# A change to a kernel

A Trainium2 kernel in raw Bass. Each change is traced through the code before it is run; then its result is given, and at the end why.

## The inputs

From the reference program:

~~~python
kernel_name = 'mk_xattn_ffn_d1_seqx_r8_4cdfe2'
~~~

The reference program's inputs, by name, type and shape:

~~~text
x: float32 [8, 128, 128]
ctx_1024: float32 [8, 128, 128]
L0_xattn_igate_w: float32 [8, 384]
L0_xattn_igate_b: float32 [8]
L0_xattn_fgate_w: float32 [8, 384]
L0_xattn_fgate_b: float32 [8]
L0_xattn_ln_scale: float32 [128]
L0_ffn_expert_tokens: float32 [8, 128]
L0_ffn_W1: float32 [8, 128, 512]
L0_ffn_b1: float32 [8, 512]
L0_ffn_W2: float32 [8, 512, 512]
L0_ffn_b2: float32 [8, 512]
L0_ffn_W3: float32 [8, 512, 128]
L0_ffn_b3: float32 [8, 128]
~~~

## The kernel

This version passes the check below. Parts that the changes do not touch are left out, as marked.

~~~python
from collections import namedtuple
from contextlib import ExitStack
import numpy as np
import concourse.bass as bass
from concourse import mybir
F32 = mybir.dt.float32
F32R = mybir.dt.float32r
BF16 = mybir.dt.bfloat16
F16 = mybir.dt.float16
I32 = mybir.dt.int32
U32 = mybir.dt.uint32
ALU = mybir.AluOpType
ACT = mybir.ActivationFunctionType
AX = mybir.AxisListType
B, S, D = 8, 128, 128
NH = 8
DH = D // NH
BH = B * NH
NE = 8
HID = 512
MC = HID // 128
# ... lines 22 to 26 left out
MAIN = 304
# ... lines 28 to 31 left out
REST = RC * 128
WARM = {"inputs": 10, "queries": 2, "gate scans": 3, "gate maxima": 5, "gate rows": 12}
PAD = 3 * 128
WIDE = 6
WIDE_SCORES = 64
LN_ORDER = ((0, 0), (1, 0), (0, 1), (1, 1), (0, 2), (1, 2), (0, 3), (1, 3))
ROUND = 1.5 * 2.0 ** 23
NC = NE * CHUNKS
# ... lines 40 to 43 left out
def build(nc, x, ctx, ctxT, gates_in, biases, lns, et, W, out):
    es = ExitStack()
    with es:
        def sb(name, shape, dt=F32):
            return es.enter_context(nc.sbuf_tensor(name, shape, dt))
        def sem(name):
            return es.enter_context(nc.semaphore(name))
        xnd = nc.dram_tensor("xn_rows", (T + PAD, D), F32, kind="Internal").ap()
# ... lines 52 to 54 left out
        identf = sb("identf", [128, 128])
        identb = sb("identb", [128, 128], BF16)
        negb = sb("negb", [128, 128], BF16)
        trib = sb("trib", [128, 128], BF16)
        onesb = sb("onesb", [128, 128], BF16)
# ... lines 60 to 66 stand in the diff
        zrow = sb("zrow", [128, D])
        ones64 = sb("ones64", [BH, S])
        onecol = sb("onecol", [128, 1])
        gwb = sb("gwb", [128, 49])
        ets = sb("ets", [NE, 2, D])
        etsum = sb("etsum", [NE, 2])
        sx = sb("sx", [128, B, NE])
# ... lines 74 to 76 left out
        smt = sb("smt", [128, 72 + 2 * NE])
        gwt, gbias = gwb[:, 0:48], gwb[:, 48:49]
        lnsb = sb("lnsb", [128, D])
# ... lines 80 to 103 left out
        def at(name, shape, dt=F32):
            return attn.enter_context(nc.sbuf_tensor(name, shape, dt))
        xs = at("xs", [128, B, D])
        cs_in = at("cs_in", [128, B, D])
        qn = at("qn", [128, B, D])
        qT = at("qT", [128, B, S])
        cT = at("cT", [128, B, S])
        v1_rows = at("v1", [128, (B * NH + WIDE - 1) * (DH + 1)])
        st1 = at("st1", [128, B, 6])
        mv1 = at("mv1", [128, B, 2])
        ln1 = at("ln1", [128, B])
        rs1 = at("rs1", [128, B])
        emT = at("emT", [128, BH])
        emTe = at("emTe", [128, BH])
        em = at("em", [BH, S])
        um = at("um", [128, S])
        parts = at("parts", [128, 3, S], BF16)
# ... lines 121 to 127 stand in the diff
        den2 = at("den2", [128, 2, 2, NH])
        den = at("den", [128, 2, 2, NH])
        rden = at("rden", [128, 2, 2, NH])
        gates = ExitStack()
        def gt(name, shape, dt=F32):
            return gates.enter_context(nc.sbuf_tensor(name, shape, dt))
        fgt = gt("fgt", [BH, S])
        nabs = gt("nabs", [BH, S])
        expn = gt("expn", [BH, S])
        logf = gt("logf", [BH, S])
        lsum = gt("lsum", [BH, S])
        cm = gt("cm", [BH, S])
# ... lines 140 to 142 left out
        hn = qT[:, 0:4, :].rearrange("p (a i) d -> p a i d", i=2)
        hl = qT[:, 4:8, :].rearrange("p (a i) d -> p a i d", i=2)
        mark = ExitStack()
        wq = mark.enter_context(nc.sbuf_tensor("wq", [128, B * (BH * 2 + NH)], F32))
        mark.close()
        st2 = at("st2", [128, 2, 2, 6])
        mv2 = at("mv2", [128, B, 2])
        ln2 = at("ln2", [128, B])
        rs2 = at("rs2", [128, B])
        x2 = cs_in
        st3 = at("st3", [128, 2, 2, 6])
        mv3 = at("mv3", [128, B, 2])
        ln3 = at("ln3", [128, B])
        rs3 = at("rs3", [128, B])
        xn = qn
# ... lines 158 to 163 stand in the diff
        oha = dec_flat[:, 4 * MAIN:4 * MAIN + B * NC].bitcast(F16).rearrange("p (n c) -> p n c", c=NC)
        attn.close()
        whi.append(sb("whi1", [128, WCOLS], F32R))
        wlo.append(sb("wlo1", [128, WCOLS], F32R))
        xg = sb("xg", [128, 2, 3, D])
        xhi = sb("xhi", [128, MAIN], F32R)
        xlo = sb("xlo", [128, MAIN], F32R)
        g1 = sb("g1", [128, MC, MAIN])
        g1h = sb("g1h", [128, MC, MAIN], F32R)
        g1l = sb("g1l", [128, MC, MAIN], F32R)
        g2 = sb("g2", [128, MC, MAIN])
        g2h = sb("g2h", [128, MC, MAIN], F32R)
# ... lines 176 to 182 stand in the diff
        qT_ps qT_done wq_zero wpad_done v1_done gates_ps
# ... lines 184 to 190 stand in the diff
        g1l_done g1h_act g2h_act l2_ps gelu2_done g2h_done g2l_done l3_ps yT_done y_ps ys_done added
        r_turn r_whi r_wlo r_ids r_bias r_gathered r_xT r_xhi r_xlo r_l1 r_gelu1 r_g1h r_g1l
        r_l2 r_gelu2 r_g2h r_g2l r_l3 r_yT r_y r_ys r_added
        """.split()
# ... lines 195 to 199 left out
        def padded(w):
            return w[:].rearrange("p (b c) -> p b c", c=BH * 2 + NH)[:, :, 0:2 * BH]\
                .rearrange("p b (g c) -> p b g c", c=BH)[:, :, :, 0:NH]
        def gate_part(src, c):
            return src.rearrange("p (g h c) -> p g h c", g=2, c=3)[:, :, :, c]\
                .unsqueeze(1).to_broadcast([128, B, 2, NH])
        def wcol(w, p, layer, k, m):
            width = D if layer == 3 else HID
            c = LAYER[layer].start + k * width + m * 128
            return w[p][:, c:c + 128]
# ... lines 210 to 219 stand in the diff
            return misc if j < B // 2 - 2 else bank[1 if j == B // 2 - 2 else 0]
        def y_bank(e, c):
            return bank[6] if e < NE - 1 else bank[c]
        def rank_cols(j, n=1):
            home = misc if j < 2 else bank[4]
# ... lines 225 to 231 stand in the diff
            return bank[6] if e == 1 else bank[5]
        block = es.enter_context(nc.Block())
        @block.sync
        def _(sp):
            half = B // 2
            sp.dma_start(xs[:, 0:half, :], x[:, 0:half, :]).then_inc(x_in[0], 16)
            for i in range(2):
                rows = slice(i * half, (i + 1) * half)
                sp.dma_start(cT[:, rows, :], ctxT[:, rows, :]).then_inc(ctxT_in[i], 16)
# ... lines 241 to 243 left out
            for e in range(NE):
                if e == 1:
                    sp.wait_ge(s.rh_zero, 4)
                    for q in range(3):
                        sp.wait_ge(s.part_done, q + 1)
                        sp.dma_start(RH[3 * NH + q:3 * NH + q + 1, :, :], parts[BH:128, q, :]).then_inc(s.max_in, 16)
                    sp.wait_ge(s.lt_ones, 1)
                    for b in range(1, B):
                        sp.dma_start(LT[0:3 * NH, b, :], parts[NH * b:NH * b + NH, :, :]).then_inc(s.lt1_in if b == 1 else s.lt_in, 16)
# ... lines 253 to 260 left out
            for j in range(B // 2):
                pair = slice(2 * j, 2 * j + 2)
                sp.wait_ge(s.x2_done, 2 * j + 2)
                sp.dma_start(out_v[:, pair, :], x2[:, pair, :]).then_inc(s.x2_out, 16)
                if j < B // 2 - 1:
                    sp.wait_ge(s.xn_done, 2 * j + 2)
# ... lines 267 to 273 left out
        def _(pool):
            g = nc.gpsimd
            g.memset(onesb[:], 1.0).then_inc(s.ones_done, 1)
            g.memset(identf[:], 0.0).then_inc(s.const_zero, 1)
# ... lines 278 to 280 left out
            g.affine_select(out=identf[:], in_=identf[:], compare_op=ALU.not_equal, fill=1.0, base=0,
                            pattern=[[-1, 128]], channel_multiplier=1).then_inc(s.const_done, 1)
            g.affine_select(out=delta[:], in_=delta[:], compare_op=ALU.is_ge, fill=0.0, base=0,
                            pattern=[[-3, NH]], channel_multiplier=1).then_inc(s.const_done, 1)
            g.memset(wq[:], 0.0).then_inc(s.wq_zero, 1)
            g.memset(wc[:], 0.0).then_inc(s.wq_zero, 1)
            g.memset(hmask[:], 0.25).then_inc(s.const_zero, 1)
            g.memset(onecol[:], 1.0).then_inc(s.const_zero, 1)
            g.memset(ones64[:], 1.0).then_inc(s.const_zero, 1)
            g.memset(identb[:], 0.0).then_inc(s.const_zero, 1)
            g.memset(negb[:], NEG).then_inc(s.const_zero, 1)
            pool.wait_ge(s.const_done, 2)
            g.affine_select(out=delta[:], in_=delta[:], compare_op=ALU.is_ge, fill=0.0, base=2,
                            pattern=[[3, NH]], channel_multiplier=-1).then_inc(s.delta_done, 1)
            pool.wait_ge(s.const_zero, 8)
            g.affine_select(out=hmask[:], in_=hmask[:], compare_op=ALU.is_ge, fill=0.0, base=0,
                            pattern=[[-DH, NH]], channel_multiplier=1).then_inc(s.const_done, 1)
            pool.wait_ge(s.gw_in, 16)
            pool.wait_ge(s.wq_zero, 2)
            for gg in range(2):
                g.tensor_tensor(padded(wc)[:, :, gg, :], gate_part(gwt, 1)[:, :, gg, :], gate_part(gwt, 2)[:, :, gg, :],
                                ALU.add).then_inc(s.wpad_done, 1)
            pool.wait_ge(s.const_done, 3)
# ... lines 304 to 310 stand in the diff
                            pattern=[[-1, 128]], channel_multiplier=1).then_inc(s.const_done, 1)
            pool.wait_ge(s.qn_done, B)
            for i in range(4):
                g.memset(RH[:, 2 * NH * i:2 * NH * (i + 1), :].bitcast(F32), 0.0).then_inc(s.rh_zero, 1)
            g.memset(LT[:].bitcast(F32), 0.0).then_inc(s.const_zero, 1)
            pool.wait_ge(s.const_zero, 9)
            g.memset(LT[0:3 * NH + 3, :, :], 1.0).then_inc(s.lt_ones, 1)
            g.memset(v1[:, :, :, DH:DH + 1], 1.0).then_inc(s.v1_done, 1)
            g.memset(v1_rows[:, B * NH * (DH + 1):], 0.0).then_inc(s.v1_done, 1)
            pool.wait_ge(s.ctx_in, 16)
            for i in range(2):
                g.tensor_copy(v1[:, 4 * i:4 * i + 4, :, 0:DH],
                              cs_in[:, 4 * i:4 * i + 4, :].rearrange("p b (h c) -> p b h c", c=DH)).then_inc(s.v1_done, 1)
# ... lines 324 to 326 left out
            g.affine_select(out=trib[:], in_=trib[:], compare_op=ALU.is_gt, fill=0.0, base=0,
                            pattern=[[1, 128]], channel_multiplier=-1).then_inc(s.const_done, 1)
            g.iota(places[:], pattern=[[1, MAIN]], base=1, channel_multiplier=0,
# ... lines 330 to 337 left out
                   allow_small_or_imprecise_dtypes=True).then_inc(s.iota_done, 1)
            def norm2(j):
                pool.wait_ge(s.rs3_done, j + 1)
# ... lines 341 to 346 stand in the diff
                pool.wait_ge(s.selv_done, b // 2 + 1)
                g.tensor_scalar(chosen(0, b), places[:], selv[:, 0, b:b + 1], None, ALU.is_equal).then_inc(s.sel0_pool, 1)
            def onehots(b):
                pool.wait_ge(s.listing_pool, 12)
                for n in range(2):
                    g.tensor_scalar(ohb[:, 2 * b + n, :], iotab[:], rf[:, b, n:n + 1], None, ALU.is_equal)\
                        .then_inc(s.onehots_pool, 1)
                    g.tensor_scalar(oha[:, 2 * b + n, :], iotab[:, 0:NC], cf[:, b, n:n + 1], tokval[:, b:b + 1],
                                    ALU.is_equal, ALU.mult).then_inc(s.onehots_pool, 1)
            def place_tokens(step):
                if step == 0:
                    pool.wait_ge(s.rank_kept, 1)
# ... lines 359 to 361 left out
                    g.tensor_tensor(beyond[:, 0], beyond[:, 0], rank_sb[:], ALU.add).then_inc(s.listing_pool, 1)
# ... lines 363 to 369 left out
                else:
# ... lines 371 to 377 left out
                    g.tensor_tensor(sl[:, 0:4, :], placed[:, 0, :, :, 0], placed[:, 0, :, :, 1], ALU.add)\
                        .then_inc(s.listing_pool, 1)
                    pool.wait_ge(s.listing_pool, 8)
                    g.tensor_scalar(slf[:, 0:4, :], sl[:, 0:4, :], 1.0 / 128, -63.5 / 128, ALU.mult, ALU.add)\
                        .then_inc(s.listing_pool, 1)
                    pool.wait_ge(s.listing_pool, 9)
                    g.tensor_scalar(cf[:, 0:4, :], slf[:, 0:4, :], ROUND, -ROUND, ALU.add, ALU.add)\
                        .then_inc(s.listing_pool, 1)
                    pool.wait_ge(s.listing_pool, 10)
                    g.tensor_scalar(minus_row[:], cf[:, 0:4, :], -128.0, None, ALU.mult).then_inc(s.listing_pool, 1)
# ... lines 388 to 395 stand in the diff
            choose_rows(3)
            norm2(2)
            choose_rows(4)
# ... lines 399 to 412 left out
            def scatter(e):
                pool.wait_ge(s.ys_done, e + 1)
                if e >= 1:
                    pool.wait_ge(s.added, 48 * e)
                for c in range(3):
                    if e == NE - 1 and c >= 1:
                        pool.wait_ge(s.ys_done, e + 1 + c)
# ... lines 420 to 464 left out
        def _(act):
# ... lines 466 to 469 left out
            act.dma_start(lnsb[:], lns.partition_broadcast(128)).then_inc(s.lns_in, 16)
            act.dma_start(smt[:, 16:88], biases).then_inc(s.biases_in, 16)
# ... lines 472 to 476 left out
            def select_heads(b):
                act.wait_ge(s.rh_zero, b // 2 + 1)
                a.activation(RH[0:3 * NH, NH * b:NH * b + NH, :], delta[:].unsqueeze(2).to_broadcast([3 * NH, NH, S]),
                             ACT.Copy).then_inc(s.rh_done, 1)
            def rsqrt1(i):
                half = slice(4 * i, 4 * i + 4)
                act.wait_ge(s.mv1_done, 4 * i + 4)
                a.activation(ln1[:, half], mv1[:, half, 1], ACT.Ln, bias=epscol[:]).then_inc(s.ln1_done, 1)
                act.wait_ge(s.ln1_done, i + 1)
                a.activation(rs1[:, half], ln1[:, half], ACT.Exp, scale=-0.5).then_inc(s.rs1_done, 1)
            act.wait_ge(s.const_zero, 2)
            rsqrt1(0)
# ... lines 489 to 498 stand in the diff
            a.activation(smt[:, 0:16], misc[:, 200:216], ACT.Copy).then_inc(s.ett_done, 1)
            act.wait_ge(s.nabs_done, 2)
            a.activation(expn[:], nabs[:], ACT.Exp).then_inc(s.softplus_done, 1)
            act.wait_ge(s.softplus_done, 1)
            a.activation(nabs[:], expn[:], ACT.Ln, bias=onecol[0:BH, :]).then_inc(s.softplus_done, 1)
# ... lines 504 to 506 left out
            a.activation(em[:], mld[:], ACT.Exp, scale=-1.0).then_inc(s.em_done, 1)
            a.activation(std1[:], ln1[:], ACT.Exp, scale=0.5).then_inc(s.std1_done, 1)
            act.wait_ge(s.part_done, 3)
            act.wait_ge(s.lt_ones, 1)
            act.dma_start(LT[0:3 * NH, 0, :], parts[0:NH, :, :]).then_inc(s.lt0_in, 16)
            for b in range(1, 3):
                select_heads(b)
            act.wait_ge(s.emT_ps, 1)
            a.activation(emT[:], misc[:, 0:BH], ACT.Copy).then_inc(s.emT_done, 1)
            def weights_hi(e, layer, pieces=range(MC)):
# ... lines 517 to 522 left out
                for a_ in [c.start + HID * k for k in (pieces if layer == 2 else (0,))]:
                    a.activation(whi[e % 2][:, a_:a_ + HID], wraw[:, e, a_:a_ + HID], ACT.Copy).then_inc(done, 1)
            def decay(b):
                if b >= 2:
                    act.wait_ge(s.pv_ps, b - 1)
# ... lines 528 to 534 stand in the diff
                    .then_inc(s.hT_done, 1)
            def rsqrt(n, j, ready):
                act.wait_ge(ready, 2 * j + 2)
                pair = slice(2 * j, 2 * j + 2)
                mv, ln, rs, done = ((mv2, ln2, rs2, s.rs2_done), (mv3, ln3, rs3, s.rs3_done))[n]
                a.activation(ln[:, pair], mv[:, pair, 1], ACT.Ln, bias=epscol[:]).then_inc(s.ln_done, 1)
                act.wait_ge(s.ln_done, LN_ORDER.index((n, j)) + 1)
# ... lines 542 to 548 stand in the diff
                a.activation(chosen(1, b), chosen(1, b), ACT.Relu, bias=1.0, scale=-1.0).then_inc(s.sel1_act, 1)
            NP = B // 2
            weights_hi(0, 1)
            weights_hi(0, 2, [0])
            for j in range(NP):
# ... lines 554 to 556 left out
                elif j == 1:
                    select_heads(4)
                elif j == 2:
# ... lines 560 to 562 left out
                if j == NP - 1:
                    act.wait_ge(s.rank_ps, 2)
                    a.activation(rank_sb[:].rearrange("p b e -> p (b e)"), rank_cols(0, 2), ACT.Copy).then_inc(s.rank_kept, 1)
# ... lines 566 to 585 left out
            def gelu(e, layer, ms=range(MC)):
                psd, done, split, high, dst, dsth, col = (
# ... lines 588 to 663 left out
        def _(dve):
# ... lines 665 to 681 left out
            for n in range(2):
# ... lines 683 to 686 left out
                v.tensor_reduce(etsum[:, n:n + 1], ets[:, n, :], axis=AX.X, op=ALU.add).then_inc(s.et_done, 1)
                dve.wait_ge(s.et_done, 3 * n + 1)
                v.scalar_tensor_tensor(out=ets[:, n, :], in0=etsum[:, n:n + 1].to_broadcast([NE, D]), scalar=-1.0 / D,
                                       in1=ets[:, n, :], op0=ALU.mult, op1=ALU.add).then_inc(s.et_done, 1)
            dve.wait_ge(s.hpick_done, 1)
            dve.wait_ge(s.qT_done, 2)
            def masked_queries(h):
                v.tensor_scalar(qm[:, h, 4:8, :], bank[4][:].rearrange("p (b t) -> p b t", t=S), hpick[:, h:h + 1], None,
                                ALU.mult).then_inc(s.qm_dve, 1)
            masked_queries(0)
            dve.wait_ge(s.gates_ps, 1)
            v.tensor_scalar(fgt[:], pv_bank[0][BH:128, 0:S], gbias[BH:128, :], None, ALU.add).then_inc(s.nabs_done, 1)
# ... lines 699 to 707 left out
            v.tensor_tensor_scan(lsum[:], ones64[:], logf[:], 0.0, ALU.mult, ALU.add).then_inc(s.scan_done, 1)
            dve.wait_ge(s.scan_done, 1)
            v.scalar_tensor_tensor(out=um[0:BH, :], in0=pv_bank[0][0:BH, 0:S], scalar=gbias[0:BH, :], in1=lsum[:],
                                   op0=ALU.add, op1=ALU.subtract).then_inc(s.scan_done, 1)
            dve.wait_ge(s.scan_done, 2)
            v.tensor_tensor_scan(cm[:], um[0:BH, :], um[0:BH, :], -3e38, ALU.max, ALU.max).then_inc(s.scan_done, 1)
            dve.wait_ge(s.scan_done, 3)
            v.tensor_scalar(um[BH:128, :], cm[:], -1.0, None, ALU.mult).then_inc(s.um_done, 1)
            v.tensor_tensor(mld[:], cm[:], lsum[:], ALU.add).then_inc(s.mld_done, 1)
            dve.wait_ge(s.um_done, 1)
            v.tensor_copy(parts[:, 0, :], um[:]).then_inc(s.part_done, 1)
            dve.wait_ge(s.part_done, 1)
            v.tensor_tensor(um1[:], um[:], parts[:, 0, :], ALU.subtract).then_inc(s.um_done, 1)
            dve.wait_ge(s.um_done, 2)
# ... lines 722 to 729 stand in the diff
                            std1[:].unsqueeze(2).to_broadcast([128, B, NE]), ALU.mult).then_inc(s.sx_done, 1)
            dve.wait_ge(s.emT_done, 1)
            v.tensor_scalar_add(emTe[:], emT[:], EPS_NORMALIZER).then_inc(s.emTe_done, 1)
            dve.wait_ge(s.iota_done, 5)
            dve.wait_ge(s.emTe_done, 1)
            def weigh(b):
# ... lines 736 to 744 stand in the diff
                for k in pieces:
                    dve.wait_ge(hi, n * e + k + 1)
                    c = slice(LAYER[layer].start + k * HID, LAYER[layer].start + (k + 1) * HID)
                    v.tensor_tensor(wlo[e % 2][:, c], wraw[:, e, c], whi[e % 2][:, c].bitcast(F32), ALU.subtract)\
                        .then_inc(lo, 1)
            def normalise(j):
                p = j % 2
                pv = pv_bank[p][:, 0:2 * NH * (DH + 1)].rearrange("p (i h c) -> p i h c", i=2, c=DH + 1)
                floor = emTe[:, 2 * NH * j:2 * NH * (j + 1)].rearrange("p (i h) -> p i h", h=NH)
                dve.wait_ge(s.pv_ps, 2 * j + 2)
                v.scalar_tensor_tensor(out=den1[:, p, :, :], in0=pv[:, :, :, DH], scalar=EPS_NORMALIZER, in1=floor,
                                       op0=ALU.add, op1=ALU.max).then_inc(s.den_done, 1)
# ... lines 757 to 763 left out
                v.tensor_tensor(hn[:, p, :, :].rearrange("p i (h c) -> p (i h) c", c=DH),
                                pv.rearrange("p i h c -> p (i h) c")[:, :, 0:DH],
                                rden[:, p, :, :].rearrange("p i h -> p (i h)").unsqueeze(2)
                                .to_broadcast([128, 2 * NH, DH]), ALU.mult).then_inc(s.hn_done, 1)
                dve.wait_ge(s.hn_done, j + 1)
                for i in range(2):
                    v.bn_stats(st2[:, p, i, :], hn[:, p, i, :]).then_inc(s.st2_done, 1)
# ... lines 771 to 776 stand in the diff
                                           in1=lnsb[:], op0=ALU.subtract, op1=ALU.mult).then_inc(s.hl_done, 1)
            def rows_wanted(r):
                if r == 1:
                    rk = rank_sb[:, 2:4, :]
                    dve.wait_ge(s.rank_kept, 1)
# ... lines 782 to 784 left out
                v.scalar_tensor_tensor(out=selv[:, :, 2 * r:2 * r + 2].rearrange("p x b -> p b x"), in0=rk[:, :, 0:2], scalar=1.0,
                                       in1=maskb[:, 2 * r:2 * r + 2, 0:2], op0=ALU.add, op1=ALU.mult).then_inc(s.selv_done, 1)
# ... lines 787 to 789 left out
            def place_tokens():
                quad = slice(4, 8)
                rk = rank_cols(2, 2).rearrange("p (i e) -> p i e", e=NE)
                dve.wait_ge(s.rank_ps, NP)
                v.tensor_scalar(beyond[:, 1], rk, float(MAIN), float(GAP), ALU.is_ge, ALU.mult).then_inc(s.listing_done, 1)
                dve.wait_ge(s.listing_done, 1)
                v.tensor_tensor(beyond[:, 1], beyond[:, 1], rk, ALU.add).then_inc(s.listing_done, 1)
# ... lines 797 to 800 left out
                v.tensor_tensor(placed[:, 1], ohk[:, quad, :, :], place[:, 1].unsqueeze(2).to_broadcast([128, 4, 2, NE]),
                                ALU.mult).then_inc(s.listing_done, 1)
                dve.wait_ge(s.listing_done, 4)
                v.tensor_reduce(sl[:, quad, :], placed[:, 1], axis=AX.X, op=ALU.add).then_inc(s.listing_done, 1)
# ... lines 805 to 857 left out
            NP = B // 2
# ... lines 859 to 891 left out
            def read_lists():
                lists = lists_bank[:, 0:NC]
                dve.wait_ge(s.lists_ps, 1)
                v.scalar_tensor_tensor(out=padterm[:], in0=lists, scalar=0.0, in1=padval[:].rearrange("p a c -> p (a c)"),
                                       op0=ALU.is_equal, op1=ALU.mult).then_inc(s.padterm_done, 1)
# ... lines 897 to 899 left out
            def low_x(e):
                dve.wait_ge(s.xhi_done, e + 1)
                v.tensor_tensor(xlo[:], x_bank(e)[:, 0:MAIN], xhi[:].bitcast(F32), ALU.subtract).then_inc(s.xlo_done, 1)
            def split_g(e, layer, ms):
# ... lines 904 to 908 left out
                for m in ms:
# ... lines 910 to 923 left out
                    v.tensor_tensor(gl[:, m, :], g[:, m, :], gh[:, m, :].bitcast(F32), ALU.subtract).then_inc(ld, 1)
            def rows_y(e):
                if e >= 2:
                    dve.wait_ge(s.added, 48 * (e - 1))
                if e == NE - 1:
                    for c in range(3):
                        dve.wait_ge(s.y_ps, e + 1 + c)
                        v.tensor_copy(ys[:, e % 2, c, :], y_bank(e, c)[:, 128 * c:128 * c + D]).then_inc(s.ys_done, 1)
                    return
                dve.wait_ge(s.y_ps, e + 1)
                v.tensor_copy(ys[:, e % 2, :, :], bank[6][:, 0:384].rearrange("p (c d) -> p c d", d=D)).then_inc(s.ys_done, 1)
            low_x(0)
            for b in range(4, B):
                choose_rows(1, b)
# ... lines 938 to 968 left out
            with dve.If(most > MAIN):
                with dve.Fori(0, NE) as e:
                    for c in range(STEPS):
# ... lines 972 to 976 left out
                        v.tensor_copy(rbias[:, 2 * MC:2 * MC + 1], smt[:, bass.ds(16 + 2 * NE * MC + e, 1)]).then_inc(s.r_bias, 1)
                        v.tensor_copy(rids[:], ids[:, bass.ds(CHUNKS * e + 3 + RC * c, RC)]).then_inc(s.r_ids, 1)
                        dve.wait_ge(s.r_xT, n)
                        v.tensor_copy(xhi[:, 0:REST], bank[5][:, 0:REST]).then_inc(s.r_xhi, 1)
# ... lines 981 to 983 left out
                        for gd, hd, ld, gt, gh, gl in ((s.r_gelu1, s.r_g1h, s.r_g1l, g1, g1h, g1l),
# ... lines 985 to 988 left out
                            v.tensor_tensor(gl[:, :, 0:REST], gt[:, :, 0:REST], gh[:, :, 0:REST].bitcast(F32),
                                            ALU.subtract).then_inc(ld, 1)
                        dve.wait_ge(s.r_l3, n)
                        dve.wait_ge(s.r_bias, n)
                        v.tensor_scalar(yT[:, 0:REST], bank[4][:, 0:REST], rbias[:, 2 * MC:2 * MC + 1], 0.5,
                                        ALU.add, ALU.mult).then_inc(s.r_yT, 1)
                        dve.wait_ge(s.r_y, n)
                        v.tensor_copy(ys[:, 0, 0:RC, :], bank[6][:, 0:REST].rearrange("p (c d) -> p c d", d=D))\
                            .then_inc(s.r_ys, 1)
        @block.tensor
        def _(pe):
            t = nc.tensor
            def keep_warm(n, scratch=bank[2]):
                for _ in range(n):
                    t.matmul(scratch[:], onesb[:], onesb[:].unsqueeze(1).to_broadcast([128, 4, 128]), start=True, stop=True)
            pe.wait_ge(s.ones_done, 1)
            keep_warm(WARM["inputs"], bank[6])
            pe.wait_ge(s.const_done, 1)
            def gate_logits(w, src, b):
                return t.matmul(pv_bank[0][:, 0:S], w[:, 2 * BH * b:2 * BH * (b + 1)], src[:, b, :],
                                start=(w is wc and b == 0), stop=(w is wq and b == B - 1))
            pe.wait_ge(s.wpad_done, 4)
            for i in range(2):
                pe.wait_ge(ctxT_in[i], 16)
                for b in range(4 * i, 4 * i + 4):
                    gate_logits(wc, cT, b)
            keep_warm(WARM["queries"])
# ... lines 1016 to 1022 stand in the diff
                if b % 4 == 0:
                    pe.wait_ge(s.qT_done, b // 4 + 1)
                last = gate_logits(wq, qT, b)
            last.then_inc(s.gates_ps, 1)
            pe.wait_ge(s.et_done, 5)
            for n in range(2):
                t.transpose(misc[:, 200 + NE * n:200 + NE * n + NE], ets[:, n, :], identf[0:NE, 0:NE]).then_inc(s.ett_ps, 1)
            def scores_x():
                pe.wait_ge(s.ett_done, 1)
                for b in range(B):
# ... lines 1033 to 1079 stand in the diff
                    pe.wait_ge(s.emT_done, 1)
                elif j == 1:
                    pe.wait_ge(s.sum_done, 2)
                    pe.wait_ge(s.selv_done, 1)
                else:
                    pe.wait_ge(s.cw_done, 2 * B - 2 if j == NP - 2 else 2 * B)
                for i in range(2):
                    last = t.transpose(score_bank(j)[:, i * S:(i + 1) * S], hn[:, j % 2, i, :], identf[:])
                last.then_inc(s.hT_ps, 1)
            def scores(j):
                pe.wait_ge(s.biases_in, 16)
                pe.wait_ge(s.hT_done, j + 1)
                for i in range(2):
                    last = t.matmul(score_bank(j)[:, 256 + 8 * i:256 + 8 * i + WIDE_SCORES], hT[:, i, :], smt[:, 8:8 + WIDE_SCORES],
                                    start=True, stop=True)
# ... lines 1095 to 1101 stand in the diff
                    pe.wait_ge(s.selv_done, 3)
                rk = rank_cols(j)
                if j < 2:
                    pe.wait_ge(s.sum_done, 2 * j + 2)
                pe.wait_ge(s.mask_done, 2 * max(j, 1))
                for b in range(2 * j):
                    t.matmul(rk.rearrange("p (i e) -> p i e", e=NE), onesb[:], maskb[:, b, :].unsqueeze(1).to_broadcast([128, 2, NE]),
# ... lines 1109 to 1112 left out
            def counts():
                pe.wait_ge(s.rank_kept, 1)
                t.matmul(misc[:, 384:384 + B * NE], onesb[:], maskb[:].rearrange("p b e -> p (b e)"), start=True, stop=True)\
                    .then_inc(s.rank_ps, 1)
            def gather_rows(x, b):
# ... lines 1118 to 1123 left out
                if b == 0:
                    pe.wait_ge(s.hn_done, NP - 1 + x)
                if b < B - 2:
                    pe.wait_ge(s.xn_done, b + 1)
                else:
                    pe.wait_ge(s.xn_last, b - B + 3)
                last = t.matmul(x_bank(x)[:, 0:MAIN], xn[:, b, :], chosen(x, b), start=(b == 0), stop=(b == B - 1))
                if b == B - 1:
                    last.then_inc(s.xT_ps, 1)
            def lists(b):
# ... lines 1134 to 1138 left out
                    pe.wait_ge(s.onehots_dve, 4 * (b - 4) + 4)
                for n in range(2 * b, 2 * b + 2):
                    last = t.matmul(lists_bank[:, 0:NC], ohb[:, n, :], oha[:, n, :],
                                    start=(n == 0), stop=(n == 2 * B - 1))
# ... lines 1143 to 1170 stand in the diff
            h_transpose(NP - 1)
            gather_rows(0, 2)
            gather_rows(0, 3)
            scores(NP - 1)
# ... lines 1175 to 1178 left out
            ranks(NP - 1)
# ... lines 1180 to 1182 left out
            def x_transpose(e):
                pe.wait_ge(gathered[e % 2], 48 * (e // 2))
                pe.wait_ge(s.xlo_done, e)
                for c in range(3):
                    n = min(128, MAIN - 128 * c)
                    last = t.transpose(bank[5][:, 128 * c:128 * c + n], xg[0:n, e % 2, c, :], identf[0:n, 0:n])
                last.then_inc(s.xT_ps, 1)
            def product(dst, e, layer, m, ks, ahi, alo, ready=None, k0=0):
                p = e % 2
                n = 3 * k0
                for k in range(k0, ks):
                    if ready is not None:
                        ready(k)
                    for w, act_ in ((whi, ahi), (wlo, ahi), (whi, alo)):
                        last = t.matmul(dst, wcol(w, p, layer, k, m), act_(k), start=(n == 0), stop=(n == 3 * (1 if layer == 1 else MC) - 1))
# ... lines 1198 to 1219 left out
            def layer3(e):
# ... lines 1221 to 1225 left out
                if e == NE - 1:
                    for n, (lo, hi) in enumerate(LAST):
                        dst = last_bank[n][:, lo:hi]
                        for k0, k1 in ((0, MC - 2), (MC - 2, MC)):
                            def ready_part(k):
                                pe.wait_ge(s.g2l_done, MC * e + k + 1 + (n if k == MC - 1 else 0))
                            last = product(dst, e, 3, 0, k1, lambda k: g2h[:, k, lo:hi], lambda k: g2l[:, k, lo:hi],
# ... lines 1233 to 1240 left out
            def y_transpose(e, chunks=range(3)):
# ... lines 1242 to 1244 left out
                for c in chunks:
# ... lines 1246 to 1248 left out
                    last = t.transpose(y_bank(e, c)[0:n, 128 * c:128 * c + D], yT[:, 128 * c:128 * c + n], identf[:])
# ... lines 1250 to 1265 left out
            with pe.If(most > MAIN):
                with pe.Fori(0, NE) as e:
                    for c in range(STEPS):
                        n = STEPS * e + c + 1
                        pe.wait_ge(s.r_gathered, 16 * RC * n)
                        for j in range(RC):
                            last = t.transpose(bank[5][:, 128 * j:128 * j + 128], xg[:, 0, j, :], identf[:])
# ... lines 1273 to 1276 left out
                        for m in range(MC):
                            last = product(bank[m][:, 0:REST], 0, 1, m, 1, lambda k: xhi[:, 0:REST], lambda k: xlo[:, 0:REST])
                        last.then_inc(s.r_l1, 1)
                        pe.wait_ge(s.r_g1l, n)
                        for m in range(MC):
                            last = product(bank[m][:, 0:REST], 0, 2, m, MC, lambda k: g1h[:, k, 0:REST],
# ... lines 1283 to 1288 left out
                        for j in range(RC):
                            last = t.transpose(bank[6][:, 128 * j:128 * j + D], yT[:, 128 * j:128 * j + 128], identf[:])
# ... lines 1291 to 1320 left out
~~~

## The check

Each version is built for the chip and then run in the instruction-level simulator with its race detector on. The run must end, and the outputs must be finite and agree with the reference within bounds. A version can fail by a data race, a semaphore race, a deadlock, NaN or inf, wrong values, a read of memory that it has not written, or a refusal by the build. The simulator fills memory that was never written with NaN and refuses most reads of bytes that still belong to an earlier tile.

## Change 1, to the kernel above

~~~diff
--- before.py
+++ after.py
@@ -60,7 +60,7 @@
         places = sb("places", [128, MAIN])
         iotab = sb("iotab", [128, 128], F16)
         hmask = sb("hmask", [128, NH])
-        hpick = sb("hpick", [128, NH // 2])
+        hpick = sb("hpick", [128, 2])
         tokval = sb("tokval", [128, B])
         padval = sb("padval", [128, NC // 3, 3])
         ebase = sb("ebase", [128, NE])
@@ -121,7 +121,7 @@
         LT = at("LT", [128, B, S], BF16)
         RH = at("RH", [128, BH, S], BF16)
         delta = at("delta", [3 * NH, NH])
-        qm = at("qm", [128, NH // 2, B, S])
+        qm = at("qm", [128, 2, B, S])
         dec = at("dec", [128, 2, NH, S])
         cw = dec
         den1 = at("den1", [128, 2, 2, NH])
@@ -158,6 +158,7 @@
         hT = at("hT", [128, 2, S])
         v1 = v1_rows[:, 0:B * NH * (DH + 1)].rearrange("p (b h c) -> p b h c", h=NH, c=DH + 1)
         qm_flat = qm[:].rearrange("p h b t -> p (h b t)")
+        rh_flat = RH[:].rearrange("p h t -> p (h t)").bitcast(F32)
         dec_flat = dec[:].rearrange("p i h t -> p (i h t)")
         wc = dec_flat[:, 0:B * (BH * 2 + NH)]
         ohb = at("ohb", [128, 2 * B, 128], F16)
@@ -176,7 +177,8 @@
         g2l = sb("g2l", [128, MC, MAIN], F32R)
         yT = sb("yT", [128, MAIN])
         ys = sb("ys", [128, 2, 3, D])
-        bank = [es.enter_context(nc.psum_tensor(f"bank{i}", [128, 512], F32)) for i in range(8)]
+        psum = es.enter_context(nc.psum_tensor("psum", [128, 8 * 512], F32))
+        bank = [psum[:, 512 * i:512 * (i + 1)] for i in range(8)]
         names = """
         gw_in x_in0 x_in1 ctxT_in0 ctxT_in1 ctx_in et_in lns_in biases_in w_in0 w_in1 w_in2 w_in3 w_in4 w_in5 w_in6 w_in7
         ones_done const_zero const_done iota_done ln1_done rs1_done std1_done st1_done mv1_done qn_done b3h_done et_done ett_ps ett_done sx_ps sx_done
@@ -184,7 +186,7 @@
         nabs_done softplus_done logf_done scan_done mld_done um_done em_done
         part_done emT_ps max_in lt0_in lt1_in lt_in emT_done emTe_done delta_done rh_done lt_ones
         hpick_done rh_zero qm_act qm_dve qk_ps arg_ps dec_done cw_done pv_ps den_done hn_done st2_done mv2_done
-        ln_done rs2_done hl_done x2_done st3_done mv3_done rs3_done xn_done xn_last hT_ps hT_done score_ps sum_done
+        ln_done rs2_done centred_done hl_done x2_done st3_done mv3_done rs3_done xn_done xn_last hT_ps hT_done score_ps sum_done
         top_done topi_done mask_done rank_ps selv_done sel_abs sel1_act sel0_pool sel_dve rank_kept listing_pool listing_done
         rf_done onehots_pool onehots_dve lists_ps padterm_done ids_done cnt_done cnti_done
         xn_out x2_out gathered0 gathered1 whi1_done whi2_done whi3_done wlo1_done wlo2_done wlo3_done xT_ps xhi_done xlo_done l1_ps gelu1_done g1h_done
@@ -210,10 +212,11 @@
         def most_tokens(engine):
             engine.wait_ge(s.cnti_done, 1)
             return engine.value_load(cnti[0:1, 0:1], min_val=0, max_val=T)
-        def qk_bank(b, half):
-            return bank[(2 * b + half) % 3]
-        arg_bank = bank[3:5]
+        qk_banks = psum[:, 0:4 * 512].rearrange("p (r c) -> p r c", c=512)[:, :, 0:2 * S]
+        qT_bank = bank[3:5]
         pv_bank = bank[5:7]
+        def arg_bank(b, half):
+            return bank[6] if (b, half) == (0, 1) else bank[4]
         misc = bank[7]
         lists_bank = bank[5]
         def score_bank(j):
@@ -225,7 +228,7 @@
             return home[:, 352 + 2 * NE * (j % 2):352 + 2 * NE * (j % 2 + n)]
         def chosen(x, b):
             if b < B - 2:
-                return qm_flat[:, MAIN * (6 * x + b):MAIN * (6 * x + b + 1)]
+                return (qm_flat, rh_flat)[x][:, MAIN * b:MAIN * (b + 1)]
             return dec_flat[:, MAIN * (2 * x + b - 6):MAIN * (2 * x + b - 5)]
         last_bank = bank[4:6]
         def x_bank(e):
@@ -304,7 +307,9 @@
             g.affine_select(out=hmask[:], in_=hmask[:], compare_op=ALU.is_ge, fill=0.0, base=DH - 1,
                             pattern=[[DH, NH]], channel_multiplier=-1).then_inc(s.const_done, 1)
             pool.wait_ge(s.const_done, 4)
-            g.tensor_tensor(hpick[:], hmask[:, 0:NH // 2], hmask[:, NH // 2:NH], ALU.add).then_inc(s.hpick_done, 1)
+            g.tensor_tensor(hmask[:, 0:4], hmask[:, 0:4], hmask[:, 4:8], ALU.add).then_inc(s.const_done, 1)
+            pool.wait_ge(s.const_done, 5)
+            g.tensor_tensor(hpick[:], hmask[:, 0:2], hmask[:, 2:4], ALU.add).then_inc(s.hpick_done, 1)
             g.affine_select(out=identb[:], in_=identb[:], compare_op=ALU.not_equal, fill=1.0, base=0,
                             pattern=[[-1, 128]], channel_multiplier=1).then_inc(s.const_done, 1)
             g.affine_select(out=negb[:], in_=negb[:], compare_op=ALU.is_gt, fill=0.0, base=0,
@@ -341,6 +346,15 @@
                 for b in (2 * j, 2 * j + 1):
                     g.tensor_scalar(xn[:, b, :], x2[:, b, :], mv3[:, b, 0:1], rs3[:, b:b + 1], ALU.subtract, ALU.mult)\
                         .then_inc(s.xn_done, 1)
+            def scaled(j):
+                pool.wait_ge(s.mv2_done, 2 * j + 2)
+                pool.wait_ge(s.lns_in, 16)
+                for i in range(2):
+                    g.tensor_scalar(hl[:, j % 2, i, :], hn[:, j % 2, i, :], mv2[:, 2 * j + i, 0:1], None, ALU.subtract)\
+                        .then_inc(s.centred_done, 1)
+                for i in range(2):
+                    pool.wait_ge(s.centred_done, 2 * j + i + 1)
+                    g.tensor_tensor(hl[:, j % 2, i, :], hl[:, j % 2, i, :], lnsb[:], ALU.mult).then_inc(s.hl_done, 1)
             def choose_rows(b):
                 if b == 0:
                     pool.wait_ge(s.qk_ps, 2 * B)
@@ -388,8 +402,11 @@
                     pool.wait_ge(s.listing_pool, 11)
                     g.tensor_tensor(rf[:, 0:4, :], minus_row[:], sl[:, 0:4, :], ALU.add).then_inc(s.listing_pool, 1)
             NP = B // 2
+            scaled(0)
             norm2(0)
+            scaled(1)
             norm2(1)
+            scaled(2)
             choose_rows(0)
             choose_rows(1)
             choose_rows(2)
@@ -489,10 +506,10 @@
             rsqrt1(1)
             for i in range(2):
                 act.wait_ge(s.qT_ps, 4 * i + 4)
-                a.activation(qT[:, 4 * i:4 * i + 4, :], arg_bank[i][:].rearrange("p (b t) -> p b t", t=S), ACT.Copy)\
+                a.activation(qT[:, 4 * i:4 * i + 4, :], qT_bank[i][:].rearrange("p (b t) -> p b t", t=S), ACT.Copy)\
                     .then_inc(s.qT_done, 1)
             act.wait_ge(s.hpick_done, 1)
-            for h in range(NH // 2):
+            for h in range(2):
                 a.activation(qm[:, h, 0:4, :], bank[3][:].rearrange("p (b t) -> p b t", t=S), ACT.Copy,
                              scale=hpick[:, h:h + 1]).then_inc(s.qm_act, 1)
             act.wait_ge(s.ett_ps, 2)
@@ -528,7 +545,7 @@
                 for half in range(2):
                     act.wait_ge(s.arg_ps, 2 * b + half + 1)
                     a.activation(dec[:, b % 2, half * 4:half * 4 + 4, :],
-                                 arg_bank[half][:].rearrange("p (h t) -> p h t", t=S), ACT.Exp).then_inc(s.dec_done, 1)
+                                 arg_bank(b, half)[:].rearrange("p (h t) -> p h t", t=S), ACT.Exp).then_inc(s.dec_done, 1)
             def keep_hT(j):
                 act.wait_ge(s.hT_ps, j + 1)
                 a.activation(hT[:], score_bank(j)[:, 0:2 * S].rearrange("p (i t) -> p i t", t=S), ACT.Copy)\
@@ -542,7 +559,7 @@
                 a.activation(rs[:, pair], ln[:, pair], ACT.Exp, scale=-0.5).then_inc(done, 1)
             def choose_rows(b):
                 if b == 0:
-                    act.wait_ge(s.qk_ps, 2 * B)
+                    act.wait_ge(s.arg_ps, 2 * B)
                 act.wait_ge(s.selv_done, b // 2 + 1)
                 a.activation(chosen(1, b), places[:], ACT.Abs, bias=selv[:, 1, b:b + 1], scale=-1.0).then_inc(s.sel_abs, 1)
                 act.wait_ge(s.sel_abs, b + 1)
@@ -722,8 +739,6 @@
             v.tensor_copy(parts[:, 1, :], um1[:]).then_inc(s.part_done, 1)
             dve.wait_ge(s.part_done, 2)
             v.tensor_tensor(parts[:, 2, :], um1[:], parts[:, 1, :], ALU.subtract).then_inc(s.part_done, 1)
-            masked_queries(2)
-            masked_queries(3)
             dve.wait_ge(s.std1_done, 1)
             dve.wait_ge(s.sx_ps, 1)
             v.tensor_tensor(sx[:], bank[6][:, 0:B * NE].rearrange("p (b e) -> p b e", e=NE),
@@ -736,9 +751,9 @@
                 for half in range(2):
                     dve.wait_ge(s.dec_done, 2 * b + half + 1)
                     dve.wait_ge(s.qk_ps, 2 * b + half + 1)
-                    v.tensor_tensor(cw[:, b % 2, half * 4:half * 4 + 4, :],
-                                    qk_bank(b, half)[:].rearrange("p (h t) -> p h t", t=S),
-                                    dec[:, b % 2, half * 4:half * 4 + 4, :], ALU.mult).then_inc(s.cw_done, 1)
+                    v.tensor_tensor(cw[:, b % 2, half * 4:half * 4 + 4, :].rearrange("p (r h) t -> p r h t", h=2),
+                                    qk_banks[:, 2 * half:2 * half + 2, :].rearrange("p r (h t) -> p r h t", t=S),
+                                    dec[:, b % 2, half * 4:half * 4 + 4, :].rearrange("p (r h) t -> p r h t", h=2), ALU.mult).then_inc(s.cw_done, 1)
             def weights_lo(e, layer, ks=range(MC)):
                 hi, lo = ((s.whi1_done, s.wlo1_done), (s.whi2_done, s.wlo2_done), (s.whi3_done, s.wlo3_done))[layer - 1]
                 pieces, n = (ks, MC) if layer == 2 else ((0,), 1)
@@ -771,6 +786,8 @@
                 for i in range(2):
                     dve.wait_ge(s.st2_done, 2 * j + i + 1)
                     v.bn_aggr(mv2[:, 2 * j + i, :], st2[:, p, i, :]).then_inc(s.mv2_done, 1)
+                if j < NP - 1:
+                    return
                 dve.wait_ge(s.mv2_done, 2 * j + 2)
                 for i in range(2):
                     v.scalar_tensor_tensor(out=hl[:, p, i, :], in0=hn[:, p, i, :], scalar=mv2[:, 2 * j + i, 0:1],
@@ -1016,7 +1033,7 @@
             def q_transpose(i):
                 for b in range(4 * i, 4 * i + 4):
                     pe.wait_ge(s.qn_done, b + 1)
-                    t.transpose(arg_bank[i][:, (b % 4) * S:(b % 4 + 1) * S], qn[:, b, :], identf[:]).then_inc(s.qT_ps, 1)
+                    t.transpose(qT_bank[i][:, (b % 4) * S:(b % 4 + 1) * S], qn[:, b, :], identf[:]).then_inc(s.qT_ps, 1)
             q_transpose(0)
             q_transpose(1)
             for b in range(B):
@@ -1033,47 +1050,52 @@
                     last = t.matmul(bank[6][:, NE * b:NE * b + NE], qT[:, b, :], smt[:, 0:NE], start=True, stop=True)
                 last.then_inc(s.sx_ps, 1)
             def logits(b):
-                pe.wait_ge(s.qm_act, 4)
+                pe.wait_ge(s.qm_act, 2)
                 if b >= 4:
-                    pe.wait_ge(s.qm_dve, 4)
-                for half in range(2):
-                    if 2 * b + half >= 3:
-                        pe.wait_ge(s.cw_done, 2 * b + half - 2)
-                    rows = slice(64 * half, 64 * half + 64)
-                    t.matmul(qk_bank(b, half)[:].rearrange("p (h t) -> p h t", t=S), cT[rows, b, :], qm[rows, :, b, :],
-                             start=True, stop=True).then_inc(s.qk_ps, 1)
-            def exponents(b):
-                if b == 0:
+                    pe.wait_ge(s.qm_dve, 2)
+                if b >= 1:
+                    pe.wait_ge(s.cw_done, 2 * b)
+                for r in range(4):
+                    rows = slice(32 * r, 32 * r + 32)
+                    last = t.matmul(bank[r][:, 0:2 * S].rearrange("p (h t) -> p h t", t=S), cT[rows, b, :], qm[rows, :, b, :],
+                                    start=True, stop=True, tile_position=(32 * r, 0))
+                    if r % 2 == 1:
+                        last.then_inc(s.qk_ps, 1)
+            def exponents(b, half):
+                if b == 0 and half == 0:
                     pe.wait_ge(s.max_in, 16 * 3)
                     pe.wait_ge(s.lt0_in, 16)
-                    pe.wait_ge(s.const_done, 6)
-                    pe.wait_ge(s.qm_dve, 4)
+                    pe.wait_ge(s.const_done, 7)
+                    pe.wait_ge(s.qm_dve, 2)
+                if (b, half) == (0, 1):
+                    pe.wait_ge(s.sx_done, 1)
                 if b == 1:
                     pe.wait_ge(s.lt1_in, 16)
                 if b == 2:
                     pe.wait_ge(s.lt_in, 16 * (B - 2))
                 pe.wait_ge(s.rh_done, b + 1)
-                for half in range(2):
-                    if b >= 1:
-                        pe.wait_ge(s.dec_done, 2 * b + half - 1)
-                    dst = arg_bank[half][:].rearrange("p (h t) -> p h t", t=S)
-                    t.matmul(dst, LT[:, b, :], RH[:, NH * b + 4 * half:NH * b + 4 * half + 4, :], start=True, stop=False)
-                    t.matmul(dst, identb[:], negb[:].unsqueeze(1).to_broadcast([128, 4, S]), start=False, stop=True)\
-                        .then_inc(s.arg_ps, 1)
-            def values(b):
-                if b % 2 == 0 and b >= 4:
-                    pe.wait_ge(s.hn_done, b // 2 - 1)
-                if b == 0:
-                    pe.wait_ge(s.v1_done, 4)
-                if b == 2:
-                    pe.wait_ge(s.sx_done, 1)
-                for h in range(NH):
-                    pe.wait_ge(s.cw_done, 2 * b + h // 4 + 1)
+                if b >= 1:
+                    pe.wait_ge(s.dec_done, 1 if (b, half) == (1, 0) else 2 * b + half)
+                dst = arg_bank(b, half)[:].rearrange("p (h t) -> p h t", t=S)
+                t.matmul(dst, LT[:, b, :], RH[:, NH * b + 4 * half:NH * b + 4 * half + 4, :], start=True, stop=False)
+                t.matmul(dst, identb[:], negb[:].unsqueeze(1).to_broadcast([128, 4, S]), start=False, stop=True)\
+                    .then_inc(s.arg_ps, 1)
+            def values(b, half):
+                if half == 0:
+                    if b % 2 == 0 and b >= 4:
+                        pe.wait_ge(s.hn_done, b // 2 - 1)
+                    if b == 0:
+                        pe.wait_ge(s.v1_done, 4)
+                    if b == 2:
+                        pe.wait_ge(s.dec_done, 2)
+                pe.wait_ge(s.cw_done, 2 * b + half + 1)
+                for h in range(4 * half, 4 * half + 4):
                     c = (DH + 1) * (NH * (b % 2) + h)
                     first = (NH * b + h) * (DH + 1)
                     last = t.matmul(pv_bank[b // 2 % 2][:, c:c + WIDE * (DH + 1)], cw[:, b % 2, h, :],
                                     v1_rows[:, first:first + WIDE * (DH + 1)], start=True, stop=True)
-                last.then_inc(s.pv_ps, 1)
+                if half == 1:
+                    last.then_inc(s.pv_ps, 1)
             def h_transpose(j):
                 pe.wait_ge(s.hn_done, j + 1)
                 if j == 0:
@@ -1095,7 +1117,7 @@
                 last.then_inc(s.score_ps, 1)
             def ranks(j):
                 if j == 0:
-                    pe.wait_ge(s.const_done, 7)
+                    pe.wait_ge(s.const_done, 8)
                 if j == 2:
                     pe.wait_ge(s.dec_done, 2 * B)
                 if j == 3:
@@ -1143,28 +1165,30 @@
                 if b == B - 1:
                     last.then_inc(s.lists_ps, 1)
             NP = B // 2
-            for j in range(NP):
-                logits(2 * j)
-                if j == 0:
-                    keep_warm(WARM["gate scans"])
-                    scores_x()
-                    keep_warm(WARM["gate maxima"])
-                    pe.wait_ge(s.em_done, 1)
-                    t.transpose(misc[:, 0:BH], em[:], identf[0:BH, 0:BH]).then_inc(s.emT_ps, 1)
-                    keep_warm(WARM["gate rows"])
-                exponents(2 * j)
-                if j >= 2:
+            logits(0)
+            keep_warm(WARM["gate scans"])
+            scores_x()
+            keep_warm(WARM["gate maxima"])
+            pe.wait_ge(s.em_done, 1)
+            t.transpose(misc[:, 0:BH], em[:], identf[0:BH, 0:BH]).then_inc(s.emT_ps, 1)
+            keep_warm(WARM["gate rows"])
+            exponents(0, 0)
+            exponents(0, 1)
+            for b in range(B):
+                j = b // 2
+                if b % 2 == 0 and j >= 2:
                     ranks(j - 2)
-                if j >= 1:
-                    values(2 * j - 1)
-                logits(2 * j + 1)
-                exponents(2 * j + 1)
-                if j >= 1:
+                if b % 2 == 1 and j >= 1:
                     h_transpose(j - 1)
-                values(2 * j)
-                if j >= 1:
+                if b + 1 < B:
+                    exponents(b + 1, 0)
+                values(b, 0)
+                if b + 1 < B:
+                    exponents(b + 1, 1)
+                    logits(b + 1)
+                values(b, 1)
+                if b % 2 == 1 and j >= 1:
                     scores(j - 1)
-            values(B - 1)
             gather_rows(0, 0)
             gather_rows(0, 1)
             ranks(NP - 2)
~~~

### Trace

1. Hunks in order.
- `hpick` goes from 4 to 2 columns; `qm` halves to [128, 2, 8, 128].
- `rh_flat` is a new F32 view of `RH`.
- Eight PSUM tensors become one `psum`, with `bank[i]` as 512-column slices.
- Semaphore `centred_done` is added.
- `qk_bank` becomes `qk_banks` (banks 0 to 3, columns 0:256). `arg_bank` becomes a function (bank 6 for (0,1), otherwise bank 4). `qT_bank` is banks 3 and 4.
- `chosen(1, b)` moves to `rh_flat`.
- Pool folds `hmask` in two adds, and `const_done` gains one count.
- Pool takes `scaled(j)` for j = 0 to 2.
- ACT makes two `qm` copies, reads the new `arg_bank`, and waits on `arg_ps` in `choose_rows`.
- DVE drops `masked_queries(2)` and `(3)`, reads two banks per `weigh` half, and returns early from `normalise`.
- PE: `logits` uses four 32-row tiles, `exponents` and `values` are split by half, and the main loop is reordered.

2. Head folding. `hmask` column n is 0.25 on partitions 16n to 16n+15. The first add gives column k heads k and k+4; the second gives `hpick` column k heads k, k+2, k+4, k+6. On rows 32r to 32r+31 column 0 keeps head 2r and column 1 keeps head 2r+1. Pool waits `const_done` 4 before the first add and 5 before the second, so both cross-instruction reads are covered. `identb`, `negb` and `trib` now bring the count to 6, 7 and 8. PE's waits of 7 and 8 match those.

3. Operands of `logits`. Row r reads `cT[rows, b, :]` (32 by 128) and `qm[rows, :, b, :]` (32 by 2 by 128) and fills `bank[r][:, 0:256]`. The tile position (32r, 0) agrees with the start partition. The Trainium skill's PSUM page forbids two row tiles writing one bank at once; here each row tile has its own bank. `weigh` half 1 reads banks 2 and 3, whose (r, h) order gives heads 4, 5, 6, 7, the order of `cw[:, b % 2, 4:8, :]`. That mapping is right.

4. Who owns banks 0 to 3 from the first `logits(0)` until it is read? `logits(0)` waits `qm_act` 2, so ACT has finished reading bank 3. It writes banks 0, 1, 2 and 3, with `qk_ps` at 1 after r = 1 and 2 after r = 3. `weigh(0)` reads banks 0 and 1 after `dec_done` 1, and banks 2 and 3 after `dec_done` 2.

5. What does PE issue between that write and that read? The new order is `logits(0)`, `keep_warm(WARM["gate scans"])`, `scores_x()`, `keep_warm(WARM["gate maxima"])`, the `em` transpose, `keep_warm(WARM["gate rows"])`, then `exponents(0, 0)`. The helper reads `def keep_warm(n, scratch=bank[2])`, and no hunk touches it. It runs `t.matmul(scratch[:], onesb[:], ... to_broadcast([128, 4, 128]), start=True, stop=True)`, which overwrites all 512 columns of bank 2 with 128.0. The counts are 3, 5 and 12 matmuls, none with another scratch argument.

6. Was bank 2 free there before? The removed `qk_bank(b, half)` was `bank[(2 * b + half) % 3]`, so `logits(0)` filled banks 0 and 1 only, and bank 2 was first written by `logits(1)`, after the last warm-up. Now bank 2 holds the products of heads 4 and 5 of batch 0.

7. Could DVE read bank 2 ahead of the warm-up? `weigh(0)` half 1 waits `dec_done` 2, which needs `arg_ps` 2, which `exponents(0, 1)` raises. PE issues that after all twenty warm-up matmuls, and the tensor-engine page says matmuls complete in program order. So on every schedule DVE reads 128.0 for heads 4 and 5. The accesses are ordered and the bytes written, so neither a race nor NaN comes of it.

8. Does it matter to the output? For batch 0, `cw` for heads 4 and 5 becomes 128 times the decay instead of the scaled dot product times the decay. The denominator column is formed from the same weights, so the ratio becomes a decay-weighted average of the value rows with all dependence on the dot product of query and key gone. The normaliser rescales but cannot restore that dependence. 32 of 128 features of batch 0 change before the layer norm, and the result goes into `x2`, the routing and the output.

9. Later logits. `logits(b)` for b ≥ 1 waits `cw_done` 2b, so all four banks of batch b−1 have been read. No warm-up is printed in the loop, so batches 1 to 7 are unaffected.

10. `arg_bank`. `exponents(0, 0)` writes bank 4 after `qm_dve` 2. `exponents(0, 1)` writes bank 6 after `sx_done` 1. `exponents(1, 0)` waits `dec_done` 1 and reuses bank 4; `exponents(1, 1)` waits 3; `exponents(7, 1)` waits 15. `values(2, 0)`, first on bank 6, waits `dec_done` 2. `values(0, 0)` uses bank 5, and its gate readers precede. These close.

11. `scaled(j)`. `mv2_done` 2j+2 covers `hn` and `mv2`. The in-place multiply waits `centred_done` 2j+i+1, and Pool is the only incrementer. `hl_done` again rises by two per pair, with j = 3 on DVE after Pool's three. The ordering of DVE's j = 3 increments against Pool's rests partly on left-out lines.

12. `chosen`. `qm_flat` holds 2048 words and six lists need 1824; `rh_flat` holds 4096. ACT's first write waits `arg_ps` 16, so PE has finished reading `RH`. A second question is aliasing after `attn.close()`. If allocation restarts at the base of `xs`, `RH` begins near byte 29844, while `xlo` covers about 28864 to 30080 and `g1` follows it. `chosen(1, 0)` would then share bytes with `xlo` and `g1`, where the old place lay under `g2h` and `g2l`. The calls of `gather_rows(1, b)` are left out, so an unordered overlap here is possible but not shown.

13. Weighing. The overwrite of bank 2 by `keep_warm` is on printed lines and holds on every schedule; it gives finite wrong values for heads 4 and 5 of batch 0. The aliasing in step 12 is a possible race that would be reported earlier, but it depends on unseen calls. The forecast is a run that ends with finite outputs differing from the reference.

Verdict before the run: it gives wrong values (chance of passing: 4 in 100).

### Result

The version failed with a data race.

~~~text
PsumBankConflict: PSUM bank conflict (core 0): DVE READ(psum) and the earlier PE WRITE(psum) both use PSUM bank 1, partitions 0-31, and nothing orders them: the earlier instruction is PE instruction #203 and engine DVE is only synchronized with PE instructions through #195.
Prior Instruction I-2322 :  PE Matmult out=[dt.float32@psum_set+640:[[4096, 128], [1, 128]]] in=[dt.float32@identf_set:[[128, 128], [1, 128]], dt.float32@qT_set+128:[[1024, 128], [1, 128]]] start_tensor_calc=True stop_tensor_calc=True is_transpose=True tile_size=(128, 128) tile_position=(0, 0)  update:S[hT_ps]++1
Current Instruction I-1363 : DVE TensorTensor wait:S[qk_ps]>=15 out=[dt.float32@dec_set+1024:[[2048, 128], [1, 512]]] in=[dt.float32@psum_set:[[4096, 128], [512, 2], [1, 256]], dt.float32@dec_set+1024:[[2048, 128], [1, 512]]] op=AluOpType.mult  update:S[cw_done]++1
~~~

## Trying a fix

The prior transpose writes `psum` offset 640, bank 1 columns 128:256; its `hT_ps` update marks the last transpose of `h_transpose(2)`. The DVE multiply waiting `qk_ps` 15 is `weigh(7)` half 0, reading banks 0 and 1. PE issues `logits(7)` in loop step 6, then `h_transpose(2)` in step 7 after only `cw_done` 14, which ends `weigh(6)`. The old rotation put batch 7 in banks 2 and 0, so 14 sufficed; the change's `qk_banks` broke that. The repair is to wait for count 15. DVE reached this read knowing PE only through #195, before #203, so its prerequisites cannot need that transpose. The same slip, overwriting unread products, is step 5's `keep_warm` on bank 2; `logits(0)` belongs after the warm-ups.

~~~diff
--- before.py
+++ after.py
@@ -1105,5 +1105,5 @@
                     pe.wait_ge(s.selv_done, 1)
                 else:
-                    pe.wait_ge(s.cw_done, 2 * B - 2 if j == NP - 2 else 2 * B)
+                    pe.wait_ge(s.cw_done, 2 * B - 1 if j == NP - 2 else 2 * B)
                 for i in range(2):
                     last = t.transpose(score_bank(j)[:, i * S:(i + 1) * S], hn[:, j % 2, i, :], identf[:])
@@ -1166,5 +1166,4 @@
                     last.then_inc(s.lists_ps, 1)
             NP = B // 2
-            logits(0)
             keep_warm(WARM["gate scans"])
             scores_x()
@@ -1173,4 +1172,5 @@
             t.transpose(misc[:, 0:BH], em[:], identf[0:BH, 0:BH]).then_inc(s.emT_ps, 1)
             keep_warm(WARM["gate rows"])
+            logits(0)
             exponents(0, 0)
             exponents(0, 1)
~~~

Count 15 frees banks 0 and 1 before the transpose, and count 16 still guards `score_bank(3)`. With `logits(0)` last, no warm-up touches bank 2 while it holds products; `exponents(0, 0)` still follows. No deadlock is expected, since both halves' exponents and logits of batch 7 are already issued. The remaining risk is step 12: `chosen(1, b)` in `rh_flat` may share bytes with `xlo`, `g1` or `g1h`, whose ordering likely rests on left-out lines. Chance of passing: 66 in 100.

The patched version read memory that it had not written, or went out of bounds.

~~~text
RuntimeError: Attempt to read data for sbuf tensor RH (id: 72) accessed memory that's potentially conflicting with
  - g1h (line 48, 
~~~

### A second try, on top of the first

The bank 1 conflict is gone and does not recur; a fault that it hid now shows, the aliasing that step 12 left open. The message, cut after `g1h`, names a read of `RH` whose bytes by then belong to `g1h`. Counted from `xs`, `RH` starts near byte 29844, so `chosen(1, 4)` and `chosen(1, 5)` cover about 34708 to 37140, while `g1h` covers about 34944 to 39808. The reader is likely `gather_rows(1, b)`, whose calls are left out. The change's move of these lists to `rh_flat` set it off; formerly they lay under `g2h`, `g2l`, `yT` and `ys`, which are filled later. The end of `RH` would still meet `g1h` and `g1l`. The repair gives the lists their own tile right after the halved `qm`, as wide as what `qm` lost, restoring the addresses of `dec` and everything after it.

~~~diff
--- before.py
+++ after.py
@@ -123,4 +123,5 @@
         delta = at("delta", [3 * NH, NH])
         qm = at("qm", [128, 2, B, S])
+        rows1 = at("rows1", [128, 2 * B * S])
         dec = at("dec", [128, 2, NH, S])
         cw = dec
@@ -159,5 +160,4 @@
         v1 = v1_rows[:, 0:B * NH * (DH + 1)].rearrange("p (b h c) -> p b h c", h=NH, c=DH + 1)
         qm_flat = qm[:].rearrange("p h b t -> p (h b t)")
-        rh_flat = RH[:].rearrange("p h t -> p (h t)").bitcast(F32)
         dec_flat = dec[:].rearrange("p i h t -> p (i h t)")
         wc = dec_flat[:, 0:B * (BH * 2 + NH)]
@@ -229,5 +229,5 @@
         def chosen(x, b):
             if b < B - 2:
-                return (qm_flat, rh_flat)[x][:, MAIN * b:MAIN * (b + 1)]
+                return (qm_flat, rows1)[x][:, MAIN * b:MAIN * (b + 1)]
             return dec_flat[:, MAIN * (2 * x + b - 6):MAIN * (2 * x + b - 5)]
         last_bank = bank[4:6]
~~~

Six lists need 1824 of the 2048 words. They now lie at about 54452 to 61748, under `g2l`, `yT` and `ys`, which are written no earlier than what covered them before. Total space equals that of the passing kernel, and `dec` returns to its old address, so it fits. ACT's `arg_ps` wait is merely stricter than needed. The remaining risk is an ordering on left-out lines or in the bank reuse after batch 7. Chance of passing: 82 in 100.

The patched version passed the check.

The run confirms that `rows1` ends the shared-byte read; that `gather_rows(1, b)` made it was a guess at left-out lines. The last patch cures it, on top of the first. "Total space equals that of the passing kernel" holds for `qm` plus `rows1`, and `dec` is back at its old place as counted from `xs`; `hpick` also lost two columns. The byte ranges in the second try rest partly on left-out lines, such as the value of `WCOLS`. Given up are the saving in `qm`, the early issue of `logits(0)`, and the overlap of `h_transpose(2)` with `weigh(7)` half 0. Moving `logits(0)` was not tested alone, and the patched version was not run on a chip.

## Why change 1 failed

The rule comes from the first message and from the PSUM page of the Trainium skill: two engines that use one bank and quadrant need an order between them, whichever columns they touch. Before the change `qk_bank(6, 1)` was bank 1 (13 % 3), so the wait that ended `weigh(6)` freed it. A chip could be harmed, through lost logits or a collision.

The runs showed a second fault, in SBUF. After `attn.close()` the memory of `RH` is given to later tensors, so a list kept there is safe only until the tensor above it is first written; the check refuses a read of bytes that by then belong to another tensor. Before the change the second set of lists followed the first in the larger `qm`, at higher addresses, under tensors that are filled later than `g1h`.

The trace in hindsight. Step 9 failed. Its premise, "all four banks of batch b−1 have been read", holds, but its conclusion that "batches 1 to 7 are unaffected" is false. It looked only for warm-up matmuls as foreign writers; no step visited `h_transpose` or `score_bank`, which still named banks 1 and 0. Listing every user of banks 0 to 3 and recomputing `2 * B - 2` against the new allocation would have shown 14 where 15 was needed.

Steps 5 to 8 hold by the printed code: `keep_warm` with `scratch=bank[2]` overwrites heads 4 and 5 of batch 0. No run showed that fault: the first stopped at the conflict, and the first try already moved `logits(0)` behind the warm-ups. Step 13's forecast of a run that ends with finite wrong outputs was false: the unordered bank access stopped the run before outputs were compared.

Step 12 suspected the right tensor. The first try's run confirmed the aliasing of `RH`. The printed part of its message names `g1h`, while the step worked out `xlo` and `g1`, for `chosen(1, 0)` alone. Counting all six lists, up to about byte 37140, would have reached `g1h`.

To carry over. When a change alters which PSUM banks a rotating buffer occupies, list every other user of those banks and recompute each hard-coded wait against the last reader under the new layout. When it moves data within memory that later tensors reuse, work out the whole new range and find which tensor is written over it, and when.
